# A change to a kernel

A Trainium2 kernel in Tile for eight cores. Each change is traced through the code before it is run; then its result is given, and at the end why.

## The inputs

From the reference program:

~~~python
kernel_name = 'mk_metaformer_d1_conv_nchw2048_r4_f9501d'
_drawn_inputs = setup_float32
def setup_float32(seed: int=0):
    np.random.seed(seed)
    _w = jnp.asarray
    def _rec_inputs():
        import jax
        import jax.numpy as jnp
        _gk = jax.random.key(0)
        x = -0.0003929 + 0.9999 * jax.random.normal(jax.random.fold_in(_gk, 1), (4, 512, 16, 32), jnp.float32)
        return x
    x = _rec_inputs()
    def _L0_conv_setup():
        import jax, jax.numpy as jnp
        import numpy as np
        B, L, H, D = (4, 512, 16, 32)
        KERNEL_SIZES = (3, 7, 15)
        C = H * D
        def _causal_dwconv(x_flat, w):
            k = w.shape[-1]
            return jax.lax.conv_general_dilated(x_flat, w, window_strides=(1,), padding=[(k - 1, 0)], dimension_numbers=('NCH', 'OIH', 'NCH'), feature_group_count=x_flat.shape[1])
        key = jax.random.key(0)
        k0, k1, k2, k3, k4 = jax.random.split(key, 5)
        x = jax.random.normal(k0, (B, L, H, D), dtype=jnp.float32)
        w3 = jax.random.normal(k1, (C, 1, 3), dtype=jnp.float32) * 0.02
        w7 = jax.random.normal(k2, (C, 1, 7), dtype=jnp.float32) * 0.02
        w15 = jax.random.normal(k3, (C, 1, 15), dtype=jnp.float32) * 0.02
        bound = 1.0 / np.sqrt(3 * D)
        w_mix = jax.random.uniform(k4, (D, 3 * D), dtype=jnp.float32, minval=-bound, maxval=bound)
        return {'x': x, 'w3': w3, 'w7': w7, 'w15': w15, 'w_mix': w_mix}
    _L0_conv_all = _L0_conv_setup()
    _L0_conv_in = {k: v for k, v in _L0_conv_all.items() if k in ('w3', 'w7', 'w15', 'w_mix')}
    del _L0_conv_all
    def _L0_ffn_setup():
        import jax, jax.numpy as jnp
        import numpy as np
        NUM_EXPERTS = 8
        TOP_K = 2
        FFN_DIM = 512
        HIDDEN_DIM = 1024
        key = jax.random.key(0)
        k0, k1, k2, k3, k4 = jax.random.split(key, 5)
        scale = 0.02
        return {'hidden_states': jax.random.normal(k0, (2, 256, FFN_DIM), dtype=jnp.float32), 'gate_w': jax.random.normal(k1, (NUM_EXPERTS, FFN_DIM), dtype=jnp.float32) * scale, 'w1': jax.random.normal(k2, (NUM_EXPERTS, FFN_DIM, HIDDEN_DIM), dtype=jnp.float32) * scale, 'w2': jax.random.normal(k3, (NUM_EXPERTS, HIDDEN_DIM, FFN_DIM), dtype=jnp.float32) * scale, 'w3': jax.random.normal(k4, (NUM_EXPERTS, FFN_DIM, HIDDEN_DIM), dtype=jnp.float32) * scale}
    _L0_ffn_all = _L0_ffn_setup()
    _L0_ffn_in = {k: v for k, v in _L0_ffn_all.items() if k in ('gate_w', 'w1', 'w2', 'w3')}
    del _L0_ffn_all
    return {'x': x, 'L0_conv_w3': _L0_conv_in['w3'], 'L0_conv_w7': _L0_conv_in['w7'], 'L0_conv_w15': _L0_conv_in['w15'], 'L0_conv_w_mix': _L0_conv_in['w_mix'], 'L0_ffn_gate_w': _L0_ffn_in['gate_w'], 'L0_ffn_w1': _L0_ffn_in['w1'], 'L0_ffn_w2': _L0_ffn_in['w2'], 'L0_ffn_w3': _L0_ffn_in['w3']}
def setup_float32(seed=0):
    import zlib
    import numpy as np
    out = dict(_drawn_inputs(seed))
    spreads = {}
    factors = {'L0_conv_w3': 4.47, 'L0_conv_w7': 3.127}
    for name, (base, spread) in spreads.items():
        noise = np.random.default_rng([zlib.crc32(name.encode()), seed]).standard_normal(out[name].shape)
        drawn = base * np.exp(spread * noise) if base else spread * noise
        out[name] = jnp.asarray(drawn.astype(out[name].dtype))
    for name, factor in factors.items():
        out[name] = (out[name] * factor).astype(out[name].dtype)
    return out
def setup_inputs():
    return {k: jnp.asarray(v).astype(jnp.bfloat16) for k, v in setup_float32(0).items()}
~~~

## The kernel

This version passes the check below.

~~~python
import concourse.bass as bass
from concourse import mybir
from concourse.libnrt import PhysicalAddress, get_dma_mask_from_physical
from concourse.replica_groups import logical_to_physical_core_id
F32 = mybir.dt.float32
BF = mybir.dt.bfloat16
I32 = mybir.dt.int32
ALU = mybir.AluOpType
ACT = mybir.ActivationFunctionType
ET = mybir.EngineType
C = 96
NCAP = 608
HALF = NCAP // 2
NB = NCAP + C
GROUPS = [list(range(8))]
SEGS = [
    [(slice(0, 160), slice(0, 160)), (slice(416, 512), slice(160, 256))],
    [(slice(160, 416), slice(0, 256))],
]
KS = [7] * 5 + [15] * 3
START0 = [(96 * i) % 512 for i in range(5)] + [(96 * h) % 512 for h in (13, 14, 15)]
START1 = [(96 * (i + 5)) % 512 for i in range(5)] + [(96 * h) % 512 for h in (10, 11, 12)]
def input_shard_spec():
    e8 = ("core_a", "core_b", "hbm")
    return {
        "x": (("core_a", "core_b"), None, None, None),
        "L0_ffn_w1": (e8, None, None),
        "L0_ffn_w2": (e8, None, None),
        "L0_ffn_w3": (e8, None, None),
    }
def kernel(tc, ins, outs):
    nc = tc.nc
    out = outs[0]
    x = ins["x"][0].rearrange("(u v) h d -> u v (h d)", v=4)
    wc3 = ins["L0_conv_w3"].rearrange("c o k -> c (o k)")
    wc7 = ins["L0_conv_w7"].rearrange("c o k -> c (o k)")
    wc15 = ins["L0_conv_w15"].rearrange("c o k -> c (o k)")
    w_mix = ins["L0_conv_w_mix"][:, :]
    gate_w = ins["L0_ffn_gate_w"][:, :]
    w1d = ins["L0_ffn_w1"][0].rearrange("(u v) h -> u v h", v=4)
    w3d = ins["L0_ffn_w3"][0].rearrange("(u v) h -> u v h", v=4)
    w2d = ins["L0_ffn_w2"][0].rearrange("(j k) f -> k j f", k=128)
    with (
        nc.allow_non_contiguous_dma("small layout loads"),
        nc.allow_low_precision("bf16 operands, fp32 accumulation"),
        tc.sbuf_pool(name="sb", bufs=1) as sb,
        tc.sbuf_pool(name="sgp", bufs=4) as sgp,
        tc.psum_pool(name="ps", bufs=8) as ps,
    ):
        def bank(name):
            return ps.tile([128, 512], F32, name=name, tag="bank")
        cnt_r = sb.tile([1, 8], F32, name="cnt_r")
        rx = [sb.tile([128, 8, C], BF, name=f"rx{k}") for k in range(4)]
        yr = [sb.tile([C, 8, 128], BF, name=f"yr{v}") for v in range(4)]
        gall = [sb.tile([128, 4, 512], BF, name=f"gall{v}") for v in range(4)]
        with tc.collective(
            replica_groups=GROUPS,
            shared_outs=[cnt_r[:]] + [t[:] for t in rx + yr + gall],
            sems=14,
        ) as cc, tc.manual_schedule(engines={ET.PE, ET.Activation, ET.DVE, ET.SP, ET.Pool}):
            s_cnt, s_x, s_y, s_g, s_l = cc.sems[0], cc.sems[1:5], cc.sems[5:9], cc.sems[9:13], cc.sems[13]
            V, S, G, T = nc.vector, nc.scalar, nc.gpsimd, nc.tensor
            pid = nc.partition_id()
            par = pid % 2
            def lin(a0, a1):
                return a0 + par * (a1 - a0) if a1 >= a0 else a0 - par * (a0 - a1)
            xt = sb.tile([128, 4, 576], BF, name="xt")
            xw = sb.tile([128, 8, 4, 96], BF, name="xw")
            xres = sb.tile([128, 4, 256], BF, name="xres")
            wtsA = sb.tile([96, 10, 7], BF, name="wtsA")
            wtsB = sb.tile([96, 6, 15], BF, name="wtsB")
            wmx = sb.tile([32, 96], BF, name="wmx")
            gws = sb.tile([8, 512], BF, name="gws")
            w1 = sb.tile([128, 4, 1024], BF, name="w1")
            w3 = sb.tile([128, 4, 1024], BF, name="w3")
            w2 = sb.tile([128, 8, 512], BF, name="w2")
            warm = sb.tile([128, 512], BF, name="warm")
            V.memset(wtsA[:], 0.0)
            V.memset(wtsB[:], 0.0)
            V.memset(warm[:], 0.0)
            nc.sync.dma_start(out=xt[:, :, 64:576], in_=x)
            S.dma_start(out=wtsA[:, 6:10, :], in_=wc7[64:448].rearrange("(h m) k -> m h k", m=96))
            nc.sync.dma_start(out=wmx[:], in_=w_mix)
            S.dma_start(out=wtsA[32:96, 5, :], in_=wc7[0:64])
            nc.sync.dma_start(out=wtsA[:, 0:5, 4:7], in_=wc3[0:480].rearrange("(h m) k -> m h k", m=96))
            nc.sync.dma_start(out=wtsA[0:32, 5, 4:7], in_=wc3[480:512])
            S.dma_start(out=wtsB[:, 1:6, :], in_=wc15[32:512].rearrange("(h m) k -> m h k", m=96))
            nc.sync.dma_start(out=wtsB[0:64, 0, 8:15], in_=wc7[448:512])
            nc.sync.dma_start(out=wtsB[64:96, 0, :], in_=wc15[0:32])
            nc.sync.dma_start(out=gws[:], in_=gate_w)
            for hh in range(2):
                nc.sync.dma_start(out=w1[:, :, hh * 512:(hh + 1) * 512], in_=w1d[:, :, hh * 512:(hh + 1) * 512])
                nc.sync.dma_start(out=w3[:, :, hh * 512:(hh + 1) * 512], in_=w3d[:, :, hh * 512:(hh + 1) * 512])
            nc.sync.dma_start(out=w2[:], in_=w2d)
            ident = sb.tile([128, 128], BF, name="ident")
            G.memset(ident[:], 0.0)
            G.affine_select(out=ident[:], in_=ident[:], compare_op=ALU.not_equal, fill=1.0,
                            base=0, pattern=[[-1, 128]], channel_multiplier=1)
            ones = sb.tile([128, 128], BF, name="ones")
            V.memset(ones[:], 1.0)
            eps6 = sb.tile([128, 1], F32, name="eps6")
            V.memset(eps6[:], 1e-6)
            mhalf = sb.tile([128, 1], F32, name="mhalf")
            V.memset(mhalf[:], -0.5)
            scr = sb.tile([128, 1], F32, name="scr")
            S.activation(out=scr[:], in_=eps6[:], func=ACT.Sqrt)
            wA = sb.tile([96, 5, 13, 32], BF, name="wA")
            wB = sb.tile([96, 3, 21, 32], BF, name="wB")
            for w, K in ((wA, 7), (wB, 15)):
                V.memset(w[:, :, 0:3, :], 0.0)
                V.memset(w[:, :, K + 3:K + 6, :], 0.0)
            xn = sb.tile([96, 8, 4, 132], BF, name="xn")
            V.memset(xn[:, :, :, 0:4], 0.0)
            one8 = sb.tile([1, 8], F32, name="one8")
            V.memset(one8[:], 1.0)
            tri = sb.tile([128, 128], BF, name="tri")
            io_i = sb.tile([128, C], I32, name="io_i")
            iota = sb.tile([128, C], BF, name="iota")
            G.iota(io_i[:], pattern=[[1, C]], base=1, channel_multiplier=0)
            def heat(n, cols=512):
                pwarm = bank("pwarm")
                for _ in range(n):
                    T.matmul(pwarm[:, 0:cols], lhsT=warm[:, 0:128], rhs=warm[:, 0:cols], start=True, stop=True)
            heat(8)
            def window(i, eng):
                base, step = (64 + 96 * i, 32) if i < 5 else (288 + 96 * (i - 5), 288)
                src = xt[:, :, bass.ds(base - par * step, 96)]
                (eng.copy if eng is S else eng.tensor_copy)(xw[:, i], src)
            wmT = sb.tile([96, 32], BF, name="wmT")
            def small_weights():
                pw = bank("pw")
                T.matmul(pw[0:96, 0:32], lhsT=wmx[:, :], rhs=ident[0:32, 0:32], start=True, stop=True)
                V.tensor_copy(wmT[:], pw[0:96, 0:32])
            def build_w(eng, i):
                if i < 5:
                    src, w, j, K = wtsA[:, bass.ds(lin(i, i + 5), 1), :], wA, i, 7
                else:
                    src, w, j, K = wtsB[:, bass.ds(lin(i - 2, i - 5), 1), :], wB, i - 5, 15
                eng.tensor_tensor(
                    out=w[:, j, 3:3 + K, :],
                    in0=src.rearrange("p o k -> p (o k)").unsqueeze(2).to_broadcast([96, K, 32]),
                    in1=wmT[:].unsqueeze(1).to_broadcast([96, K, 32]), op=ALU.mult)
            q = sb.tile([96, 8], F32, name="q")
            vr = sb.tile([96, 8], F32, name="vr")
            sd = sb.tile([96, 8], F32, name="sd")
            rs = sb.tile([96, 8], F32, name="rs")
            nm = sb.tile([96, 8], F32, name="nm")
            st = sb.tile([96, 8, 6], F32, name="st")
            mv = sb.tile([96, 8, 2], F32, name="mv")
            junk = sb.tile([128, 512], BF, name="junk")
            pts = {}
            grams = {}
            POS = {1: 0, 2: 1, 0: 2, 3: 3, 4: 4, 5: 5, 6: 6, 7: 7}
            SLOT = {p: i for i, p in POS.items()}
            def win(i, l_low):
                return xw[:, i, l_low, :]
            def gram(sl):
                pg = bank("pgram")
                for p in range(sl.start, sl.stop):
                    i, k = SLOT[p], p - sl.start
                    for vv in range(4):
                        T.matmul(pg[0:96, k * 96:(k + 1) * 96], lhsT=win(i, vv), rhs=win(i, vv),
                                 start=vv == 0, stop=vv == 3)
                    for vv in range(4):
                        T.matmul(pg[0:96, 400 + k:401 + k], lhsT=win(i, vv), rhs=ones[:, 0:1],
                                 start=vv == 0, stop=vv == 3)
                grams[sl.start] = pg
            def transp(i):
                pt = bank("pt")
                for vv in range(4):
                    T.matmul(pt[0:96, vv * 128:(vv + 1) * 128], lhsT=win(i, 3 - vv), rhs=ident[:],
                             start=True, stop=True)
                pts[i] = pt
            def bn(p):
                V.bn_stats(st[:, p, :], pts[SLOT[p]][0:96, :])
            def bn2(p):
                V.bn_aggr(mv[:, p, :], st[:, p, :])
                S.activation(out=sd[:, p:p + 1], in_=mv[:, p, 1:2], func=ACT.Sqrt, bias=eps6[0:96, :])
            def bn3(p):
                V.reciprocal(rs[:, p:p + 1], sd[:, p:p + 1])
                V.scalar_tensor_tensor(out=nm[:, p:p + 1], in0=mv[:, p, 0:1], scalar=-1.0, in1=rs[:, p:p + 1],
                                       op0=ALU.mult, op1=ALU.mult)
            def stats(sl):
                pg = grams[sl.start]
                n = sl.stop - sl.start
                ss = nm[:, sl]
                V.tensor_scalar(ss, pg[0:96, 400:400 + n], -1.0 / 512, None, op0=ALU.mult)
                for k in range(n):
                    V.scalar_tensor_tensor(out=junk[0:96, 0:96], in0=pg[0:96, k * 96:(k + 1) * 96], scalar=1.0,
                                           in1=ident[0:96, 0:96], op0=ALU.mult, op1=ALU.mult,
                                           accum_out=q[:, sl.start + k:sl.start + k + 1])
                    if k == 0:
                        V.scalar_tensor_tensor(out=vr[:, sl], in0=ss, scalar=-512.0, in1=ss,
                                               op0=ALU.mult, op1=ALU.mult)
                V.tensor_tensor(out=vr[:, sl], in0=vr[:, sl], in1=q[:, sl], op=ALU.add)
                V.tensor_scalar(vr[:, sl], vr[:, sl], 0.0, None, op0=ALU.max)
                S.activation(out=sd[:, sl], in_=vr[:, sl], func=ACT.Sqrt, bias=eps6[0:96, :], scale=1.0 / 512)
            def stats2(sl):
                V.reciprocal(rs[:, sl], sd[:, sl])
                V.tensor_tensor(out=nm[:, sl], in0=nm[:, sl], in1=rs[:, sl], op=ALU.mult)
            def evict(i, eng):
                src = pts[i][0:96, :].rearrange("p (v u) -> p v u", v=4)
                p = POS[i]
                if eng is S:
                    S.activation(out=xn[:, i, :, 4:132], in_=src, func=ACT.Identity,
                                 bias=nm[:, p:p + 1], scale=rs[:, p:p + 1])
                else:
                    V.tensor_scalar(xn[:, i, :, 4:132], src, rs[:, p:p + 1], nm[:, p:p + 1],
                                    op0=ALU.mult, op1=ALU.add)
            gA, gB = slice(2, 5), slice(5, 8)
            window(1, V)
            window(2, S)
            window(3, V)
            window(4, S)
            G.tensor_copy(xt[:, :, 0:64], xt[:, :, 512:576])
            window(0, G)
            window(5, G)
            small_weights()
            for i in (1, 2, 0, 3, 4):
                build_w(G, i)
            for i in range(5, 8):
                build_w(G, i)
            transp(1)
            transp(2)
            transp(3)
            transp(4)
            gram(gA)
            transp(0)
            bn(0)
            bn2(0)
            bn(1)
            bn3(0)
            bn2(1)
            evict(1, S)
            window(6, S)
            window(7, V)
            stats(gA)
            bn3(1)
            evict(2, S)
            stats2(gA)
            evict(0, V)
            evict(3, S)
            evict(4, S)
            x1 = sb.tile([128, 4, 256], BF, name="x1")
            cps = [None, None]
            def conv(i):
                b = i // 4
                if cps[b] is None:
                    cps[b] = bank("cp")
                cp = cps[b]
                K = KS[i]
                w = wA[:, i] if i < 5 else wB[:, i - 5]
                wf = w.rearrange("p k d -> p (k d)")
                offs = list(range(-(K - 1), 4))
                for o in offs:
                    ph, du = o % 4, o // 4
                    st0 = o + K - 1
                    T.matmul(cp[:, (i % 4) * 128:(i % 4 + 1) * 128],
                             lhsT=xn[:, i, 3 - ph, 4 + du:132 + du],
                             rhs=wf[:, st0 * 32:st0 * 32 + 128],
                             start=o == offs[0], stop=o == offs[-1])
            def resid(b, s0, s1):
                cpv = cps[b][:].rearrange("p (s v d) -> p v s d", s=4, v=4)
                c = slice(b * 128 + s0 * 32, b * 128 + s1 * 32)
                V.tensor_tensor(
                    out=x1[:, :, c].rearrange("p v (s d) -> p v s d", d=32),
                    in0=cpv[:, :, s0:s1, :],
                    in1=xres[:, ::-1, c].rearrange("p v (s d) -> p v s d", d=32),
                    op=ALU.add)
            G.tensor_copy(xres[:, :, 0:160], xt[:, :, bass.ds(64 + par * 160, 160)])
            G.tensor_copy(xres[:, :, 160:256], xt[:, :, bass.ds(480 - par * 96, 96)])
            conv(1)
            gram(gB)
            stats(gB)
            transp(5)
            stats2(gB)
            conv(2)
            transp(6)
            conv(0)
            transp(7)
            conv(3)
            evict(5, S)
            evict(6, V)
            evict(7, S)
            S.activation(out=scr[:], in_=eps6[:], func=ACT.Silu)
            resid(0, 0, 4)
            gwT = sb.tile([128, 4, 9], BF, name="gwT")
            ngs = sb.tile([128, 8], F32, name="ngs")
            V.memset(gwT[:, :, 8:9], 1.0)
            pg = bank("pg")
            g4 = gws[:].rearrange("e (u v) -> e v u", v=4)
            for vv in range(4):
                T.matmul(pg[:, vv * 8:(vv + 1) * 8], lhsT=g4[:, 3 - vv, :], rhs=ident[0:8, 0:8],
                         start=True, stop=True)
            V.tensor_copy(gwT[:, :, 0:8], pg[:, 0:32].rearrange("p (v e) -> p v e", v=4))
            conv(4)
            for vv in range(4):
                T.matmul(pg[:, 40:48], lhsT=ones[:], rhs=gwT[:, vv, 0:8], start=vv == 0, stop=vv == 3)
            V.tensor_scalar(ngs[:], pg[:, 40:48], -1.0 / 512, None, op0=ALU.mult)
            G.affine_select(out=tri[:], in_=ones[:], compare_op=ALU.is_gt, fill=0.0,
                            base=0, pattern=[[1, 128]], channel_multiplier=-1)
            V.tensor_copy(iota[:], io_i[:])
            xc = [sb.tile([128, NB], BF, name=f"xc{k}") for k in range(4)]
            for k in range(4):
                G.memset(xc[k][:], 0.0)
            y = sb.tile([128, 4, NB], BF, name="y")
            G.memset(y[:, :, NCAP:NB], 0.0)
            tn = sb.tile([128, 2, 512], BF, name="tn")
            z = sb.tile([128, 2, 8], F32, name="z")
            mx = sb.tile([128, 2, 8], F32, name="mx")
            mask = sb.tile([128, 2, 8], BF, name="mask")
            pm = sb.tile([128, 2, 8], F32, name="pm")
            sm = sb.tile([128, 2], F32, name="sm")
            ssq = sb.tile([128, 2], F32, name="ssq")
            v2 = sb.tile([128, 2], F32, name="v2")
            rs2 = sb.tile([128, 2], F32, name="rs2")
            nm2 = sb.tile([128, 2], F32, name="nm2")
            P = sb.tile([128, 2, 8, C], BF, name="P")
            pTs, pps = [None, None], [None, None]
            pl = bank("pl")
            def logits(t):
                tk = slice(t * 128, (t + 1) * 128)
                for vv in range(4):
                    T.matmul(pl[:, t * 16:t * 16 + 9], lhsT=x1[:, vv, tk], rhs=gwT[:, vv, :],
                             start=vv == 0, stop=vv == 3)
            pG = bank("pG")
            def tokT(t):
                tk = slice(t * 128, (t + 1) * 128)
                for vv in range(4):
                    T.matmul(pG[:, tk], lhsT=x1[:, vv, tk], rhs=x1[:, vv, tk], start=vv == 0, stop=vv == 3)
                pTs[t] = bank("pT")
                for vv in range(4):
                    T.matmul(pTs[t][:, vv * 128:(vv + 1) * 128], lhsT=x1[:, vv, tk], rhs=ident[:],
                             start=True, stop=True)
            def route(t):
                c = slice(t, t + 1)
                V.tensor_copy(sm[:, c], pl[:, t * 16 + 8:t * 16 + 9])
                V.scalar_tensor_tensor(out=z[:, t, :], in0=ngs[:], scalar=sm[:, c],
                                       in1=pl[:, t * 16:t * 16 + 8], op0=ALU.mult, op1=ALU.add)
                V.scalar_tensor_tensor(out=v2[:, c], in0=sm[:, c], scalar=-1.0 / 512 ** 2, in1=sm[:, c],
                                       op0=ALU.mult, op1=ALU.mult)
                V.max(out=mx[:, t, :], in_=z[:, t, :])
                V.tensor_scalar(nm2[:, c], sm[:, c], -1.0 / 512, None, op0=ALU.mult)
                V.tensor_scalar(mask[:, t, :], z[:, t, :], mx[:, t, 1:2], None, op0=ALU.is_ge)
            def lnstat(t):
                c = slice(t, t + 1)
                V.scalar_tensor_tensor(out=junk[:, 0:128], in0=pG[:, t * 128:(t + 1) * 128], scalar=1.0 / 512,
                                       in1=ident[:], op0=ALU.mult, op1=ALU.mult, accum_out=ssq[:, c])
                V.tensor_scalar(v2[:, c], v2[:, c], ssq[:, c], 0.0, op0=ALU.add, op1=ALU.max)
            def lnstat2(t):
                c = slice(t, t + 1)
                V.tensor_scalar(v2[:, c], v2[:, c], 1e-5, None, op0=ALU.add)
                G.tensor_tensor(out=rs2[:, c], in0=v2[:, c], in1=mhalf[:], op=ALU.pow)
                G.tensor_tensor(out=nm2[:, c], in0=nm2[:, c], in1=rs2[:, c], op=ALU.mult)
            def lnapply(t):
                c = slice(t, t + 1)
                S.activation(out=tn[:, t, 0:256], in_=pTs[t][:, 0:256],
                             func=ACT.Identity, bias=nm2[:, c], scale=rs2[:, c])
                V.tensor_scalar(tn[:, t, 256:512], pTs[t][:, 256:512], rs2[:, c], nm2[:, c],
                                op0=ALU.mult, op1=ALU.add)
            def place_mm(t):
                pps[t] = bank("pp")
                T.matmul(pps[t][:, 0:8], lhsT=tri[:], rhs=mask[:, t, :], start=True, stop=t == 0)
                if t == 1:
                    T.matmul(pps[t][:, 0:8], lhsT=ones[:], rhs=mask[:, 0, :], start=False, stop=True)
                    for tt in range(2):
                        T.matmul(pps[t][:, 8:16], lhsT=ones[:], rhs=mask[:, tt, :], start=tt == 0, stop=tt == 1)
            cnt = sb.tile([1, 8], F32, name="cnt")
            def place(t):
                V.scalar_tensor_tensor(out=pm[:, t, :], in0=pps[t][:, 0:8], scalar=1.0, in1=mask[:, t, :],
                                       op0=ALU.add, op1=ALU.mult)
            def place2(t):
                V.tensor_tensor(out=P[:, t], in0=iota[:].unsqueeze(1).to_broadcast([128, 8, C]),
                                in1=pm[:, t, :].unsqueeze(2).to_broadcast([128, 8, C]), op=ALU.is_equal)
            logits(0)
            tokT(0)
            conv(5)
            route(0)
            lnstat(0)
            place_mm(0)
            place(0)
            lnstat2(0)
            conv(6)
            place2(0)
            lnapply(0)
            resid(1, 0, 2)
            conv(7)
            resid(1, 2, 3)
            resid(1, 3, 4)
            heat(2)
            logits(1)
            tokT(1)
            route(1)
            heat(2)
            place_mm(1)
            lnstat(1)
            place(1)
            lnstat2(1)
            V.tensor_copy(cnt[:], pps[1][0:1, 8:16])
            place2(1)
            lnapply(1)
            inc = cc.remote_dma_broadcast_einops(cnt_r[:], cnt[:], remote_sem=s_cnt, rearrange="R p S -> S p R")
            cc.wait_inc(s_cnt, inc, acquire=[cnt_r[:]])
            xs = [sb.tile([128, 8, C], BF, name=f"xs{k}") for k in range(4)]
            pds = {}
            def disp_mm(vv, hh, t):
                if t == 0:
                    pds[vv, hh] = bank("pd")
                T.matmul(pds[vv, hh][:, 0:4 * C], lhsT=tn[:, t, vv * 128:(vv + 1) * 128],
                         rhs=P[:, t, 4 * hh:4 * hh + 4, :].rearrange("p e s -> p (e s)"),
                         start=t == 0, stop=t == 1)
            def disp_ev(vv):
                for hh in range(2):
                    o = xs[vv][:, 4 * hh:4 * hh + 4, :]
                    i_ = pds[vv, hh][:, 0:4 * C].rearrange("p (e s) -> p e s", e=4)
                    if hh == 0:
                        V.tensor_copy(o, i_)
                    else:
                        S.copy(o, i_)
                inc = cc.remote_dma_broadcast_einops(rx[vv][:], xs[vv][:], remote_sem=s_x[vv],
                                                     rearrange="R p S s -> S p R s")
                cc.wait_inc(s_x[vv], inc, acquire=[rx[vv][:]])
            for vv in range(2):
                for hh in range(2):
                    disp_mm(vv, hh, 0)
            heat(3)
            for vv in range(2):
                for hh in range(2):
                    disp_mm(vv, hh, 1)
                disp_ev(vv)
            for hh in range(2):
                disp_mm(2, hh, 0)
                disp_mm(2, hh, 1)
            disp_ev(2)
            csum = sb.tile([1, 8], F32, name="csum")
            V.tensor_tensor_scan(out=csum[:], data0=one8[:], data1=cnt_r[:], initial=0.0,
                                 op0=ALU.mult, op1=ALU.add)
            offi = sb.tile([1, 8], I32, name="offi")
            V.tensor_scalar(offi[:], csum[:], float(NCAP), None, op0=ALU.min)
            for hh in range(2):
                disp_mm(3, hh, 0)
                disp_mm(3, hh, 1)
            disp_ev(3)
            offs = [0]
            for c in (slice(0, 4), slice(4, 8)):
                offs += nc.values_load_multi_w_load_instructions(
                    offi[0:1, c], engines=(ET.DVE, ET.PE), min_val=0, max_val=NCAP,
                    skip_runtime_bounds_check_because="clamped to NCAP")[1]
            zs = sb.tile([128, 2], F32, name="zs")
            hrs = sb.tile([128, 2], F32, name="hrs")
            gm = sb.tile([128, 2, 8], F32, name="gm")
            G.tensor_tensor(out=zs[:], in0=mx[:, :, 0], in1=mx[:, :, 1], op=ALU.add)
            G.tensor_scalar(hrs[:], rs2[:], 0.5, None, op0=ALU.mult)
            G.tensor_scalar(gm[:], z[:], 2.0, None, op0=ALU.mult)
            G.tensor_tensor(out=gm[:], in0=gm[:], in1=zs[:].unsqueeze(2).to_broadcast([128, 2, 8]), op=ALU.subtract)
            for t in range(2):
                S.activation(out=gm[:, t, :], in_=gm[:, t, :], func=ACT.Tanh, scale=hrs[:, t:t + 1])
            G.tensor_scalar(gm[:], gm[:], 0.5, 0.5, op0=ALU.mult, op1=ALU.add)
            Pg = sb.tile([128, 2, 8, C], BF, name="Pg")
            for t in range(2):
                G.tensor_tensor(out=Pg[:, t], in0=P[:, t], in1=gm[:, t, :].unsqueeze(2).to_broadcast([128, 8, C]),
                                op=ALU.mult)
            for vv in range(4):
                for r in range(8):
                    V.tensor_copy(xc[vv][:, bass.ds(offs[r], C)], rx[vv][:, r])
            heat(8)
            PgT = sb.tile([C, 8, 256], BF, name="PgT")
            for e2 in range(4):
                pq = bank("pq")
                for k in range(4):
                    e, t = 2 * e2 + k // 2, k % 2
                    T.matmul(pq[0:C, k * 128:(k + 1) * 128], lhsT=Pg[:, t, e, :], rhs=ident[:],
                             start=True, stop=True)
                S.copy(PgT[:, 2 * e2:2 * e2 + 2, :].rearrange("p e t -> p (e t)"), pq[0:C, :])
            hT = sb.tile([128, 8, NCAP], BF, name="hT")
            ph = {}
            def ffn_in(j, hh, vs):
                cs = slice(hh * HALF, (hh + 1) * HALF)
                if vs[0] == 0:
                    ph[j, hh] = (bank("p1"), bank("p3"))
                for pt_, w in zip(ph[j, hh], (w1, w3)):
                    for vv in vs:
                        T.matmul(pt_[:, 0:HALF], lhsT=w[:, 3 - vv, j * 128:(j + 1) * 128],
                                 rhs=xc[vv][:, cs], start=vv == 0, stop=vv == 3)
                if vs[-1] == 3:
                    p1, p3 = ph[j, hh]
                    sg = sgp.tile([128, HALF], BF, name="sg", tag="sg")
                    S.activation(out=sg[:], in_=p1[:, 0:HALF], func=ACT.Silu)
                    V.tensor_tensor(out=hT[:, j, cs], in0=sg[:], in1=p3[:, 0:HALF], op=ALU.mult)
            for vv in range(4):
                for j in range(2):
                    for hh in range(2):
                        ffn_in(j, hh, (vv,))
            for j in range(2, 8):
                for hh in range(2):
                    ffn_in(j, hh, (0, 1, 2, 3))
            w2v = w2[:].rearrange("k j (u v) -> k j v u", v=4)
            def ffn_out(vv, hh):
                cs = slice(hh * HALF, (hh + 1) * HALF)
                py = bank("py")
                for j in range(8):
                    T.matmul(py[:, 0:HALF], lhsT=w2v[:, j, 3 - vv, :], rhs=hT[:, j, cs],
                             start=j == 0, stop=j == 7)
                if hh == 0:
                    V.tensor_copy(y[:, vv, cs], py[:, 0:HALF])
                else:
                    S.copy(y[:, vv, cs], py[:, 0:HALF])
            def send_back(vv):
                ys = sb.tile([C, 8, 128], BF, name=f"ys{vv}")
                for r4 in range(2):
                    pr = bank("pr")
                    for k in range(4):
                        r = 4 * r4 + k
                        T.matmul(pr[0:C, k * 128:(k + 1) * 128], lhsT=y[:, vv, bass.ds(offs[r], C)],
                                 rhs=ident[:], start=True, stop=True)
                    o = ys[:, 4 * r4:4 * r4 + 4, :].rearrange("p r u -> p (r u)")
                    if r4 == 0:
                        V.tensor_copy(o, pr[0:C, :])
                    else:
                        S.copy(o, pr[0:C, :])
                inc = cc.remote_dma_broadcast_einops(yr[vv][:], ys[:], remote_sem=s_y[vv],
                                                     rearrange="R p S u -> S p R u")
                cc.wait_inc(s_y[vv], inc, acquire=[yr[vv][:]])
            obs = {}
            def combine(vv):
                pc = bank("pc")
                for e in range(8):
                    T.matmul(pc[:, 0:256], lhsT=yr[vv][:, e, :], rhs=PgT[:, e, :], start=e == 0, stop=e == 7)
                ob = obs[vv] = sb.tile([128, 256], BF, name=f"ob{vv}")
                V.tensor_tensor(out=ob[:], in0=pc[:, 0:256], in1=x1[:, vv, :], op=ALU.add)
            def gather(vv, done):
                ob = obs[vv]
                ov = out.rearrange("b (u v) h d -> v u b (h d)", v=4)[3 - vv]
                for arm in tc.SwitchCoreId([ET.Pool, ET.SP]):
                    rank = arm.logical % 8
                    dst = logical_to_physical_core_id(arm.logical - rank, arm.node_id_4)
                    to = PhysicalAddress.from_phys(dst, node_id=arm.node_id_4)
                    mask_ = get_dma_mask_from_physical(arm.pa.phys, dst)
                    for c, o in SEGS[rank % 2]:
                        cc.remote_dma(gall[vv][:, rank // 2, c], ob[:, o], remote_sem=s_g[vv],
                                      local_sem=s_l, pid=to.pnc, routing_id=to.rid, dma_engine_mask=mask_)
                    if rank == 0:
                        inc = 0
                        for r in range(8):
                            src = logical_to_physical_core_id(arm.logical + r, arm.node_id_4)
                            inc += len(SEGS[r % 2]) * get_dma_mask_from_physical(src, dst).bit_count()
                        cc.wait_inc(s_g[vv], inc, acquire=[gall[vv][:]])
                        for b in (0, 2):
                            nc.sync.dma_start(out=ov[:, b:b + 2], in_=gall[vv][:, b:b + 2])
                    if done:
                        cc.wait_inc(s_l, 4 * len(SEGS[rank % 2]) * mask_.bit_count(),
                                    acquire_for_writing=[o[:] for o in obs.values()], block_collective=True)
            ffn_out(0, 0)
            ffn_out(0, 1)
            ffn_out(1, 0)
            send_back(0)
            ffn_out(1, 1)
            ffn_out(2, 0)
            send_back(1)
            ffn_out(2, 1)
            ffn_out(3, 0)
            send_back(2)
            combine(0)
            gather(0, False)
            ffn_out(3, 1)
            combine(1)
            send_back(3)
            gather(1, False)
            combine(2)
            gather(2, False)
            combine(3)
            gather(3, True)
~~~

## The check

Each version is built for the chip and then run in the instruction-level simulator with its race detector on. The run must end, and the outputs must be finite and agree with the reference within bounds. A version can fail by a data race, a semaphore race, a deadlock, NaN or inf, wrong values, a read of memory that it has not written, or a refusal by the build. The simulator fills memory that was never written with NaN and refuses most reads of bytes that still belong to an earlier tile. Tile gives a tile its slot at its first write; tiles of one tag take their slots in the order in which the code first writes them, while other ready work may be reordered; a deadlock over slots is found when the kernel is built.

## Change 1, to the kernel above

~~~diff
--- before.py
+++ after.py
@@ -56,14 +56,10 @@
         with tc.collective(
             replica_groups=GROUPS,
             shared_outs=[cnt_r[:]] + [t[:] for t in rx + yr + gall],
-            sems=14,
+            sems=15,
         ) as cc, tc.manual_schedule(engines={ET.PE, ET.Activation, ET.DVE, ET.SP, ET.Pool}):
-            s_cnt, s_x, s_y, s_g, s_l = cc.sems[0], cc.sems[1:5], cc.sems[5:9], cc.sems[9:13], cc.sems[13]
+            s_cnt, s_x, s_y, s_g, s_l, s_ly = cc.sems[0], cc.sems[1:5], cc.sems[5:9], cc.sems[9:13], cc.sems[13], cc.sems[14]
             V, S, G, T = nc.vector, nc.scalar, nc.gpsimd, nc.tensor
-            pid = nc.partition_id()
-            par = pid % 2
-            def lin(a0, a1):
-                return a0 + par * (a1 - a0) if a1 >= a0 else a0 - par * (a0 - a1)
             xt = sb.tile([128, 4, 576], BF, name="xt")
             xw = sb.tile([128, 8, 4, 96], BF, name="xw")
             xres = sb.tile([128, 4, 256], BF, name="xres")
@@ -75,9 +71,13 @@
             w3 = sb.tile([128, 4, 1024], BF, name="w3")
             w2 = sb.tile([128, 8, 512], BF, name="w2")
             warm = sb.tile([128, 512], BF, name="warm")
+            eps6 = sb.tile([128, 1], F32, name="eps6")
+            V.memset(eps6[:], 1e-6)
+            scr = sb.tile([128, 1], F32, name="scr")
+            S.activation(out=scr[:], in_=eps6[:], func=ACT.Sqrt)
             V.memset(wtsA[:], 0.0)
+            V.memset(warm[:], 0.0)
             V.memset(wtsB[:], 0.0)
-            V.memset(warm[:], 0.0)
             nc.sync.dma_start(out=xt[:, :, 64:576], in_=x)
             S.dma_start(out=wtsA[:, 6:10, :], in_=wc7[64:448].rearrange("(h m) k -> m h k", m=96))
             nc.sync.dma_start(out=wmx[:], in_=w_mix)
@@ -98,12 +98,8 @@
                             base=0, pattern=[[-1, 128]], channel_multiplier=1)
             ones = sb.tile([128, 128], BF, name="ones")
             V.memset(ones[:], 1.0)
-            eps6 = sb.tile([128, 1], F32, name="eps6")
-            V.memset(eps6[:], 1e-6)
             mhalf = sb.tile([128, 1], F32, name="mhalf")
             V.memset(mhalf[:], -0.5)
-            scr = sb.tile([128, 1], F32, name="scr")
-            S.activation(out=scr[:], in_=eps6[:], func=ACT.Sqrt)
             wA = sb.tile([96, 5, 13, 32], BF, name="wA")
             wB = sb.tile([96, 3, 21, 32], BF, name="wB")
             for w, K in ((wA, 7), (wB, 15)):
@@ -117,6 +113,7 @@
             io_i = sb.tile([128, C], I32, name="io_i")
             iota = sb.tile([128, C], BF, name="iota")
             G.iota(io_i[:], pattern=[[1, C]], base=1, channel_multiplier=0)
+            pars = {e: e.partition_id() % 2 for e in (V, S, G)}
             def heat(n, cols=512):
                 pwarm = bank("pwarm")
                 for _ in range(n):
@@ -124,7 +121,7 @@
             heat(8)
             def window(i, eng):
                 base, step = (64 + 96 * i, 32) if i < 5 else (288 + 96 * (i - 5), 288)
-                src = xt[:, :, bass.ds(base - par * step, 96)]
+                src = xt[:, :, bass.ds(base - pars[eng] * step, 96)]
                 (eng.copy if eng is S else eng.tensor_copy)(xw[:, i], src)
             wmT = sb.tile([96, 32], BF, name="wmT")
             def small_weights():
@@ -133,9 +130,9 @@
                 V.tensor_copy(wmT[:], pw[0:96, 0:32])
             def build_w(eng, i):
                 if i < 5:
-                    src, w, j, K = wtsA[:, bass.ds(lin(i, i + 5), 1), :], wA, i, 7
+                    src, w, j, K = wtsA[:, bass.ds(i + pars[eng] * 5, 1), :], wA, i, 7
                 else:
-                    src, w, j, K = wtsB[:, bass.ds(lin(i - 2, i - 5), 1), :], wB, i - 5, 15
+                    src, w, j, K = wtsB[:, bass.ds(i - 2 - pars[eng] * 3, 1), :], wB, i - 5, 15
                 eng.tensor_tensor(
                     out=w[:, j, 3:3 + K, :],
                     in0=src.rearrange("p o k -> p (o k)").unsqueeze(2).to_broadcast([96, K, 32]),
@@ -228,12 +225,12 @@
             transp(0)
             bn(0)
             bn2(0)
-            bn(1)
-            bn3(0)
-            bn2(1)
-            evict(1, S)
             window(6, S)
             window(7, V)
+            bn3(0)
+            evict(1, S)
+            bn(1)
+            bn2(1)
             stats(gA)
             bn3(1)
             evict(2, S)
@@ -242,12 +239,13 @@
             evict(3, S)
             evict(4, S)
             x1 = sb.tile([128, 4, 256], BF, name="x1")
-            cps = [None, None]
+            CB = [0, 0, 0, 0, 1, 1, 1, 2]
+            cps = {}
             def conv(i):
-                b = i // 4
-                if cps[b] is None:
+                b = CB[i]
+                if b not in cps:
                     cps[b] = bank("cp")
-                cp = cps[b]
+                k = i - CB.index(b)
                 K = KS[i]
                 w = wA[:, i] if i < 5 else wB[:, i - 5]
                 wf = w.rearrange("p k d -> p (k d)")
@@ -255,20 +253,21 @@
                 for o in offs:
                     ph, du = o % 4, o // 4
                     st0 = o + K - 1
-                    T.matmul(cp[:, (i % 4) * 128:(i % 4 + 1) * 128],
+                    T.matmul(cps[b][:, k * 128:(k + 1) * 128],
                              lhsT=xn[:, i, 3 - ph, 4 + du:132 + du],
                              rhs=wf[:, st0 * 32:st0 * 32 + 128],
                              start=o == offs[0], stop=o == offs[-1])
-            def resid(b, s0, s1):
-                cpv = cps[b][:].rearrange("p (s v d) -> p v s d", s=4, v=4)
-                c = slice(b * 128 + s0 * 32, b * 128 + s1 * 32)
+            def resid(b):
+                s0, n = CB.index(b), CB.count(b)
+                cpv = cps[b][:, 0:n * 128].rearrange("p (s v d) -> p v s d", s=n, v=4)
+                c = slice(s0 * 32, (s0 + n) * 32)
                 V.tensor_tensor(
                     out=x1[:, :, c].rearrange("p v (s d) -> p v s d", d=32),
-                    in0=cpv[:, :, s0:s1, :],
+                    in0=cpv,
                     in1=xres[:, ::-1, c].rearrange("p v (s d) -> p v s d", d=32),
                     op=ALU.add)
-            G.tensor_copy(xres[:, :, 0:160], xt[:, :, bass.ds(64 + par * 160, 160)])
-            G.tensor_copy(xres[:, :, 160:256], xt[:, :, bass.ds(480 - par * 96, 96)])
+            G.tensor_copy(xres[:, :, 0:160], xt[:, :, bass.ds(64 + pars[G] * 160, 160)])
+            G.tensor_copy(xres[:, :, 160:256], xt[:, :, bass.ds(480 - pars[G] * 96, 96)])
             conv(1)
             gram(gB)
             stats(gB)
@@ -283,7 +282,7 @@
             evict(6, V)
             evict(7, S)
             S.activation(out=scr[:], in_=eps6[:], func=ACT.Silu)
-            resid(0, 0, 4)
+            resid(0)
             gwT = sb.tile([128, 4, 9], BF, name="gwT")
             ngs = sb.tile([128, 8], F32, name="ngs")
             V.memset(gwT[:, :, 8:9], 1.0)
@@ -377,16 +376,15 @@
             conv(5)
             route(0)
             lnstat(0)
+            conv(6)
             place_mm(0)
             place(0)
             lnstat2(0)
-            conv(6)
             place2(0)
             lnapply(0)
-            resid(1, 0, 2)
             conv(7)
-            resid(1, 2, 3)
-            resid(1, 3, 4)
+            resid(1)
+            resid(2)
             heat(2)
             logits(1)
             tokT(1)
@@ -461,17 +459,12 @@
                 G.tensor_tensor(out=Pg[:, t], in0=P[:, t], in1=gm[:, t, :].unsqueeze(2).to_broadcast([128, 8, C]),
                                 op=ALU.mult)
             for vv in range(4):
-                for r in range(8):
-                    V.tensor_copy(xc[vv][:, bass.ds(offs[r], C)], rx[vv][:, r])
-            heat(8)
-            PgT = sb.tile([C, 8, 256], BF, name="PgT")
-            for e2 in range(4):
-                pq = bank("pq")
-                for k in range(4):
-                    e, t = 2 * e2 + k // 2, k % 2
-                    T.matmul(pq[0:C, k * 128:(k + 1) * 128], lhsT=Pg[:, t, e, :], rhs=ident[:],
-                             start=True, stop=True)
-                S.copy(PgT[:, 2 * e2:2 * e2 + 2, :].rearrange("p e t -> p (e t)"), pq[0:C, :])
+                sem = tc.alloc_semaphore(f"compact{vv}")
+                with tc.tile_critical(done={(sem, 1): [xc[vv], rx[vv]]}):
+                    for r in range(8):
+                        cp = V.tensor_copy(xc[vv][:, bass.ds(offs[r], C)], rx[vv][:, r])
+                    cp.then_inc(sem, 1)
+            heat(5)
             hT = sb.tile([128, 8, NCAP], BF, name="hT")
             ph = {}
             def ffn_in(j, hh, vs):
@@ -487,6 +480,15 @@
                     sg = sgp.tile([128, HALF], BF, name="sg", tag="sg")
                     S.activation(out=sg[:], in_=p1[:, 0:HALF], func=ACT.Silu)
                     V.tensor_tensor(out=hT[:, j, cs], in0=sg[:], in1=p3[:, 0:HALF], op=ALU.mult)
+            PgT = sb.tile([C, 8, 256], BF, name="PgT")
+            def gate_matrix():
+                for e2 in range(4):
+                    pq = bank("pq")
+                    for k in range(4):
+                        e, t = 2 * e2 + k // 2, k % 2
+                        T.matmul(pq[0:C, k * 128:(k + 1) * 128], lhsT=Pg[:, t, e, :], rhs=ident[:],
+                                 start=True, stop=True)
+                    S.copy(PgT[:, 2 * e2:2 * e2 + 2, :].rearrange("p e t -> p (e t)"), pq[0:C, :])
             for vv in range(4):
                 for j in range(2):
                     for hh in range(2):
@@ -494,6 +496,8 @@
             for j in range(2, 8):
                 for hh in range(2):
                     ffn_in(j, hh, (0, 1, 2, 3))
+                if j == 5:
+                    gate_matrix()
             w2v = w2[:].rearrange("k j (u v) -> k j v u", v=4)
             def ffn_out(vv, hh):
                 cs = slice(hh * HALF, (hh + 1) * HALF)
@@ -505,6 +509,7 @@
                     V.tensor_copy(y[:, vv, cs], py[:, 0:HALF])
                 else:
                     S.copy(y[:, vv, cs], py[:, 0:HALF])
+            yss = []
             def send_back(vv):
                 ys = sb.tile([C, 8, 128], BF, name=f"ys{vv}")
                 for r4 in range(2):
@@ -518,7 +523,8 @@
                         V.tensor_copy(o, pr[0:C, :])
                     else:
                         S.copy(o, pr[0:C, :])
-                inc = cc.remote_dma_broadcast_einops(yr[vv][:], ys[:], remote_sem=s_y[vv],
+                yss.append(ys)
+                inc = cc.remote_dma_broadcast_einops(yr[vv][:], ys[:], remote_sem=s_y[vv], local_sem=s_ly,
                                                      rearrange="R p S u -> S p R u")
                 cc.wait_inc(s_y[vv], inc, acquire=[yr[vv][:]])
             obs = {}
@@ -564,9 +570,11 @@
             gather(0, False)
             ffn_out(3, 1)
             combine(1)
+            gather(1, False)
             send_back(3)
-            gather(1, False)
             combine(2)
             gather(2, False)
             combine(3)
             gather(3, True)
+            cc.wait_inc(s_ly, 4 * nc.gpsimd.remote_dma_broadcast_local_sem_inc,
+                        acquire_for_writing=[t[:] for t in yss], block_collective=True)
~~~

### Trace

1. Hunks in the diff's order.
 - `sems=15` adds `s_ly = cc.sems[14]`; the shared `pid`, `par` and `lin` go.
 - `eps6`, `scr` and the first Sqrt move ahead of the memsets; `warm` is cleared before `wtsB`.
 - `pars` holds one parity per engine for V, S and G; `window`, `build_w` and `xres` use it.
 - `window(6, S)`, `window(7, V)`, `bn3(0)`, `evict(1, S)`, `bn(1)`, `bn2(1)` change order.
 - `CB` spreads conv over three PSUM tiles of tag "bank"; `resid(b)` takes a whole tile.
 - `conv(6)` moves ahead of `place_mm(0)`; residuals become `resid(1)`, `resid(2)`.
 - The 32 compaction copies go into four `tile_critical` blocks, each with a new semaphore; `heat(8)` becomes `heat(5)`.
 - The `PgT` build becomes `gate_matrix()`, called after j == 5.
 - `send_back` gets `local_sem=s_ly` and `yss`; `gather(1)` precedes `send_back(3)`; a final wait on `s_ly` is added.

2. Semaphore indices. `cc.sems[0]`, `1:5`, `5:9`, `9:13`, `13`, `14` make 1+4+4+4+1+1 = 15, equal to `sems=15`. No index is shared.

3. Does a removed name survive? `par` was read in `window`, `lin`, and the two `xres` copies; all four are rewritten. `pid=to.pnc` in `gather` is a keyword, not the variable. Window 5 has base 288, step 288; window 7 has base 480, giving 480..576 or 192..288, inside 576. For `build_w`, old `lin(i, i+5)` is i + 5·par, matching `i + pars[eng] * 5`. Old `lin(5-2, 5-5)` is 3 − 3·par; the new form gives 3 or 0. For i = 7 it gives 5 or 2, and `wtsB` has six rows. Every engine used is a key: windows use V, S, G, and `build_w` uses G. The values are unchanged; each address now comes from its own engine's parity.

4. `eps6` is written by `V.memset(eps6[:], 1e-6)` before the Sqrt reads it, and all later readers keep the name. The DMAs into `wtsA` and `wtsB` still follow both memsets. Tile derives these edges. Closed.

5. The statistics reorder. `evict(1, S)` reads `rs[:, 0:1]` and `nm[:, 0:1]`, since POS[1] = 0; `bn3(0)` writes both just before. `bn3(0)` reads `sd` from `bn2(0)`, still earlier. `bn(1)` reads `pts[2]`, made by `transp(2)`. `window(6, S)` now stands before `evict(1, S)` but needs only `xt`, including columns 0..64 filled by the earlier G copy; at most 384..480 or 96..192 are read. `gram(gB)` and `transp(6)` read it later. No cycle: DVE work before `bn3(0)` needs nothing from the moved evict.

6. Conv indices. `k = i - CB.index(b)`: conv(4) gives 0, conv(6) gives 2, conv(7) gives 0 in tile 2. Columns are 0..128, 256..384, 0..128. `resid(1)`: s0 = 4, n = 3, PSUM columns 0..384 viewed as (3, 4, 32), output columns 128..224. `resid(2)`: s0 = 7, n = 1, output 224..256. `resid(0)`: 0..128. All 256 columns of `x1` are written once, before `logits(1)` and `tokT(1)`, while token block 0 needs only `resid(0)`. The operand shapes match: [128, 4, n, 32].

 Could a `start` in one group damage a neighbour? The Trainium skill's PSUM page says a first matmul clears the bank's bits, not data, over its quadrants. Groups in one tile run one after another on TensorE, so none is reopened after a later start. Closed.

7. Can the third conv tile block the eight banks? At conv(7) the first-write order has been pg, cp1, pl, pG, pT0, pp0, cp2. `resid(0)` frees cp0 and the `ngs` op frees pg. Live at most: cp1, pl, pG, pT0, pp0, cp2, six banks. `heat(2)` takes a seventh; pT1 may take the eighth. `resid(1)`, `resid(2)`, `place(0)`, `lnapply(0)` all stand before `logits(1)` and release cp1, cp2, pp0, pT0 without later PE work. So the second heat tile and pp1 find banks.

 Earlier: pwarm, pw, four pt, pgram, pt0 fill eight; cp0 takes pwarm's, pgram(gB) takes pw's, and pt5 needs one release, for example pt1 after `evict(1, S)`, which conv(1) already requires. No cycle.

8. `conv(6)` before `place_mm(0)`. conv(6) needs `evict(6, V)`, which stands in the DVE order well before `route(0)`. `place(0)` waits for `place_mm(0)`, which waits for conv(6) and `mask`. All go forward.

9. Compaction. Each block copies r = 0..7 into `xc[vv][:, bass.ds(offs[r], C)]`, then `cp.then_inc(sem, 1)` on the eighth. Example: counts 60, 70 give offsets 0, 60, 130; copy 0 writes 0..96, copy 1 writes 60..156, copy 2 writes 130..226. The copies overlap on purpose: a later one replaces the earlier tail. Can copy 1's bytes at 60..96 be overwritten by copy 0? Both are on VectorE, whose queue the PSUM page calls strict FIFO. The VectorE page warns that the flush is no fence for a read after a write; here no copy reads `xc`, so only write order matters. These copies share a start quadrant, so they are not held, and two may overlap in the pipe. Identical copies through one in-order pipe write in order. How the race detector rates two same-queue writes without a wait is not shown, so a remainder stays.

 Does one increment cover eight copies? The same FIFO makes the eighth finish last, and `done={(sem, 1): [xc[vv], rx[vv]]}` names both the written and the read tile. Each of the four semaphores is fresh and rises 0 to 1 once. Zeroing of `xc` and arrival of `rx` precede through Tile's tracked accesses. `cp` as a name is not read by `conv` any more. The last offset is at most 608, so 608..704 stays inside NB = 704.

10. `PgT`. It is written by `gate_matrix()` in the j loop and read first in `combine(0)`, later. Banks: the first FFN loop holds 2·2·2 = 8 tiles. Are other holders free? The pd tiles are released by `disp_ev`, pl by `route(1)`, pp1 by `place(1)` and the `cnt` copy, pwarm by PE. At j = 5 the pq tiles wait only for p1/p3 releases by Silu and the DVE product, both issued earlier, and `Pg` comes from Pool. `S.copy` follows the j = 5 Silu. GpSimd touches no PSUM here. No cycle.

11. `s_ly`. Four broadcasts increment it, and the only wait asks for `4 * nc.gpsimd.remote_dma_broadcast_local_sem_inc`, the sum of all four. The Trainium skill's DMA page warns that a partial count on a shared semaphore proves nothing for one transfer; the full total leaves no ambiguity. `yss` holds the four `ys` tiles at that point. The constant's value is not printed.

12. `gather(1)` before `send_back(3)`. `obs[1]` comes from `combine(1)`, which needs `yr[1]`; every core issued `send_back(1)` earlier. If rank 0 waits for `s_g[1]`, the other ranks reach their `gather(1)` without rank 0's `send_back(3)`: their Pool work before it needs only send_backs 0..2. No cross-core cycle. All cores keep one order, and `combine(3)` still follows `send_back(3)`.

13. Weighing. No shape, bank count or wait was found wrong. The riskiest access is the unordered-by-semaphore overlapping write in step 9, closed by VectorE's in-order queue and by the `then_inc` on the last copy; a detector stricter than that would report a data race. Next is the unseen increment constant. The forecast is that the version passes.

Verdict before the run: it passes the check (chance of passing: 79 in 100).

### Result

The version failed with a data race.

~~~text
concourse.bass_interp.WorkerRaceCondition: Worker process crashed during simulation: 2 (exit code 1), 3 (exit code 1), 6 (exit code 1), 7 (exit code 1)
Worker 2 raised bass_rust.RaceCondition: Single-core race (core 1)
WRITE(xc0_422) without proper synchronization with prior op WRITE(xc0_422) which is DVE instruction #83, but this WRITE is only synchronized with DVE instructions through #81.
Prior Instruction I-662 : DVE TensorCopy wait:S[DMAHOSTGEN2_88]>=16 out=[dt.bfloat16@xc0_422_set:[[704, 128], [1, 96]]] in=[dt.bfloat16@rx0_104_set:[[768, 128], [1, 96]]]  layer=timed_kernel
Current Instruction I-663 : DVE TensorCopy out=[dt.bfloat16@xc0_422_set:R[DVE_tmp_16465][[704, 128], [1, 96]]] in=[dt.bfloat16@rx0_104_set+96:[[768, 128], [1, 96]]]  layer=timed_kernel
Prior Instruction Traceback:
File "kernel.py", line 465, in kernel
cp = V.tensor_copy(xc[vv][:, bass.ds(offs[r], C)], rx[vv][:, r])
Current Instruction Traceback:
File "kernel.py", line 465, in kernel
cp = V.tensor_copy(xc[vv][:, bass.ds(offs[r], C)], rx[vv][:, r])
(The other workers' errors
~~~

## Trying a fix

Step 9 named this risk and wrongly let the in-order queue settle it. I-662 (r = 0, DVE #83) and I-663 (r = 1) both write xc0_422; I-663 is synchronized only through #81. `tile_critical` needs its own wait between overlapping copies. The other workers' errors are cut off.

~~~diff
--- before.py
+++ after.py
@@ -461,8 +461,9 @@
             for vv in range(4):
                 sem = tc.alloc_semaphore(f"compact{vv}")
-                with tc.tile_critical(done={(sem, 1): [xc[vv], rx[vv]]}):
+                with tc.tile_critical(done={(sem, 8): [xc[vv], rx[vv]]}):
                     for r in range(8):
-                        cp = V.tensor_copy(xc[vv][:, bass.ds(offs[r], C)], rx[vv][:, r])
-                    cp.then_inc(sem, 1)
+                        if r > 0:
+                            V.wait_ge(sem, r)
+                        V.tensor_copy(xc[vv][:, bass.ds(offs[r], C)], rx[vv][:, r]).then_inc(sem, 1)
             heat(5)
             hT = sb.tile([128, 8, NCAP], BF, name="hT")
~~~

Copy r now starts only after the count r, which the r earlier copies supply, so every overlapping pair is ordered in all four blocks. The eighth copy brings the count to 8, which `done` names. The copies form a chain on one engine, so no wait can starve. Left over are the manual wait inside the critical block and the unprinted `s_ly` constant, which the first race may have hidden; both look sound, so a pass is likely. Chance of passing: 84 in 100.

The patched version passed the check.

The pass confirms that the waits on `sem` order the copies and that `done` at count 8 holds; the patched version was not run on a chip. The patch cures the fault and keeps the four critical blocks. It gives up the single increment per block and any overlap of its copies in the pipe. `s_ly` and the moved `gather(1, False)` passed only together with the rest, so neither is proven alone.

## Why change 1 failed

The deciding rule comes from the message: two overlapping writes on VectorE need a wait or an explicit drain that orders them. Before the change the copies stood in plain loops, where Tile tracked each write and placed those waits.

For a chip: the PSUM page calls VectorE's queue strict FIFO, and the VectorE page measures stale same-engine reads after a write. Whether these two writes would do harm is unclear, and it was not run.

The trace in hindsight. Step 9 reached the right pair, then closed on "Identical copies through one in-order pipe write in order", treating FIFO issue as completion order. The PSUM page gives FIFO for the queue, and the VectorE page lets a next op that is not held start early; an order of starts alone is not the completed-write order that the detector asks for. Step 9 left the detector as "a remainder" instead of asking which wait sat between the copies. The printed code showed none, and a critical section takes synchronization between its own copies out of Tile's hands.

Step 13 called this "closed by VectorE's in-order queue", which repeats the error. Step 5 also says that `window(6, S)` needs columns 0..64 of `xt`; by the ranges it gives itself, 384..480 or 96..192, that window reads none of them. This slip and step 7's count of six live banks have no part in the failure. Steps 6, 11 and 12 are not contradicted, since the patched version keeps their lines and passed.

To carry over. When a change moves instructions into a `tile_critical` block and one writes bytes that another reads or writes, and TensorE does not run both, look for a wait, a chain of waits or, on one engine, an explicit drain that orders each such pair, even when VectorE runs both. Ranges with runtime addresses count as overlapping unless their values rule it out. In a block that holds only compute instructions of one engine, a single increment on the last instruction publishes the block to others but orders nothing inside it.
